# AdaLN gated-scan mixer, gated FFN and top-2 mixture of experts

A Trainium2 kernel in raw Bass, and a series of changes to it. Each change is traced through the code, then its result is given.

The first `nc.Block()` carries eight blocks of 512 tokens through a software pipeline: in step `r` the engines start block `r` on the normalisation and gated scan, run the FFN of block `r - 2`, and route block `r - 3`. Steps 4 to 7 run as two turns of a `Fori`, so counts are written with `q.v` and `q.half`, and many buffers alternate by `q.par`. For each routed block Pool scatters every token row twice into the DRAM buffer `routed`, eight indirect DMAs that count 16 each on `scattered[q.par]`. The second block pads each expert's rows in `routed`, loads tiles of 128 rows, applies the experts to 71 of them, and adds the results into `out` with accumulating indirect DMAs. Semaphores order all engines by hand, and SBUF is laid out by explicit offsets, with a kept region of `keep` bytes above `top_at`.

## The inputs

The reference program's inputs, by name, type and shape:

~~~text
L0_attn_x: float32 [2, 2048, 256]
L0_attn_rms_mix_w: float32 [256]
L0_attn_rms_ffn_w: float32 [256]
L0_attn_Wg: float32 [256, 256]
L0_attn_bg: float32 [256]
L0_attn_Wv: float32 [256, 256]
L0_attn_bv: float32 [256]
L0_attn_Wd: float32 [256, 256]
L0_attn_bd: float32 [256]
L0_attn_W_gate: float32 [768, 256]
L0_attn_W_up: float32 [768, 256]
L0_attn_W_out: float32 [256, 768]
L0_ffn_router_w: float32 [256, 8]
L0_ffn_w1: float32 [8, 256, 704]
L0_ffn_v1: float32 [8, 256, 704]
L0_ffn_w2: float32 [8, 704, 256]
L0_ffn_bias: float32 [256]
L0_c: float32 [2, 256]
L0_wmod: float32 [256, 1536]
~~~

## The kernel

This version passes the check below. Parts that the changes do not touch are left out, as marked.

~~~python
from contextlib import ExitStack
import numpy as np
import concourse.bass as bass
from concourse import mybir
P = 128
B, S, D = 2, 2048, 256
T = B * S
KD = D // P
BLK = 512
TPB = BLK // P
NBLK = T // BLK
FA = 768
KFA = FA // P
E, F, TOPK = 8, 704, 2
KF = -(-F // P)
F_LAST = F - (KF - 1) * P
FH = F // 2
ROW = D + E + 1
REGION = T + P
ROWS = E * REGION + P
MOE_TILES = (TOPK * T + E * (P - 1)) // P
PAD_TILE = MOE_TILES
EXPW = KD * 2 * F + KF * D
EPS_LN, EPS_RMS = 1e-5, 1e-6
ALU = mybir.AluOpType
ACT = mybir.ActivationFunctionType
AX = mybir.AxisListType
F32, F32R = mybir.dt.float32, mybir.dt.float32r
BF16, I32, U32 = mybir.dt.bfloat16, mybir.dt.int32, mybir.dt.uint32
C_ID, C_TRI, C_IOTA, C_OFF, C_TOK, C_PAD = 0, P, 2 * P, 2 * P + TPB * E, 2 * P + TPB * E + E, 2 * P + TPB * E + E + B * TPB
C_TILE = C_PAD + 1
C_N = C_TILE + 1
V_BIAS, V_MIX, V_FFN, V_N = 0, 3 * KD, 4 * KD, 5 * KD
M_S1, M_A1, M_S2, M_A2, M_GBB, M_N = 0, 1, 2, 3, 4, 5
def constants():
# ... lines 36 to 39 left out
    c[:, C_IOTA:C_IOTA + TPB * E] = np.tile(np.arange(E), TPB)
# ... lines 41 to 48 left out
    def __init__(self, n, turn=None):
        self.n, self.turn = n, turn
        self.par = n % 2
        self.v = n if turn is None else turn * 2 + n
        self.half = n // 2 if turn is None else turn + n // 2
    def near(self, d):
        return Block512(self.n + d, self.turn)
# ... lines 56 to 63 left out
def adaln_moe_kernel(nc, x, gvd_t, gu_t, out_t, vecs, cond_t, wmod, bias, router, w13, w2, consts, out):
    RING = 5
    ring = ring_plan(RING)
    ctx = ExitStack()
    base = (nc.sbuf_base + 63) // 64 * 64
    place = [base + E * EXPW * 4]
    def at(name, shape, dt, offset=None):
        size = int(np.prod(shape[1:])) * (2 if dt == BF16 else 4)
        if offset is None:
            offset = place[0]
            place[0] = (offset + size + 31) // 32 * 32
        return nc.alloc_sbuf_tensor_at(name, shape, dt, offset=offset)
    with ctx:
        def sem(name):
            return ctx.enter_context(nc.semaphore(name))
        RES = 1
        experts = at("experts", [P, E * EXPW], F32, base)
        keep = ((C_N + B * 2 * D + P + E + ROW + 2) * 4 + 6 * 32 + 31) // 32 * 32
        top_at = nc.sbuf_usable_end // 32 * 32 - keep
        place[0] = top_at
        cn = at("cn", [P, C_N], F32)
        gates = at("gates", [P, B, 2, D], F32)
        tab = at("tab", [P, P], I32)
        counts_i = at("counts_i", [P, E], I32)
        pad_rows = at("pad_rows", [P, ROW], F32)
        g_mark = at("g_mark", [P, 2], F32)
        place[0] = base + E * EXPW * 4
        x_moe = at("x_moe", [P, 2, ROW], F32)
        xT_moe = at("xT_moe", [P, 2, KD, P], F32)
        gelu_moe = at("gelu_moe", [P, 2, FH], F32)
        hid_moe = at("hid_moe", [P, F], F32)
        hidT_moe = at("hidT_moe", [P, KF, P], F32)
        y_moe = at("y_moe", [P, 2, 2, D], F32)
        gate_moe = at("gate_moe", [P, 2, 4], F32)
        tok_moe = at("tok_moe", [P, 2, 1], I32)
        assert place[0] <= top_at
        place[0] = base
        gvd_raw = at("gvd_raw", [P, KD, 3 * D], F32)
        assert place[0] <= base + RES * EXPW * 4
        place[0] = base + RES * EXPW * 4
        gvd_hi, gvd_lo = (at(f"gvd_{s}", [P, KD, 3 * D], F32R) for s in ("hi", "lo"))
        gu_hi, gu_lo = (at(f"gu_{s}", [P, KD, 2 * FA], F32R) for s in ("hi", "lo"))
        out_hi, out_lo = (at(f"out_{s}", [P, KFA, D], F32R) for s in ("hi", "lo"))
        hid_at = place[0]
        hid_hi, hid_lo = (at(f"hid_{s}", [P, KFA, BLK], F32R) for s in ("hi", "lo"))
        gu_raw = at("gu_raw", [P, KD, 2 * FA], F32, hid_at)
        wmod_sb = at("wmod_sb", [P, KD, 6 * D], F32, hid_at + KD * 2 * FA * 4)
        assert hid_at + 2 * KD * 2 * FA * 4 <= place[0]
        xnT_hi, xnT_lo = (at(f"xnT_{s}", [P, KD, BLK], F32R) for s in ("hi", "lo"))
        xn2T_hi, xn2T_lo = (at(f"xn2T_{s}", [P, KD, BLK], F32R) for s in ("hi", "lo"))
        mod = at("mod", [P, B, M_N, D], F32)
        x_sb = at("x_sb", [P, TPB, D], F32)
        x_again = at("x_again", [P, TPB, D], F32)
        h_sb = at("h_sb", [P, 2, TPB, D], F32)
        xa_sb = at("xa_sb", [P, 2, TPB, D], F32)
        g_raw = at("g_raw", [P, B * 2 * D], F32, place[0])
        xo_sb = at("xo_sb", [P, TPB, D], F32)
        xn_sb = at("xn_sb", [P, TPB, D], F32)
        sg_sb = at("sg_sb", [P, KD, BLK], F32)
        tv_sb = at("tv_sb", [P, KD, BLK], F32)
        dec_sb = at("dec_sb", [P, KD, BLK], F32)
        sig_sb = at("sig_sb", [P, 2, BLK], F32)
        gg_sb = at("gg_sb", [P, 2, BLK], F32)
        hf_sb = at("hf_sb", [P, 2, BLK], F32)
        rows = at("rows", [P, 2, TPB, ROW], F32)
        ct_rep = at("ct_rep", [P, KD * B, P], F32, place[0])
        hT_sb = at("hT_sb", [P, KD, BLK], F32)
        squares = at("squares", [P, TPB, D], F32)
        squares2 = at("squares2", [P, TPB, D], F32)
        vec = at("vec", [P, V_N], F32)
        rw_sb = at("rw_sb", [P, KD, E], F32)
        bias_row = at("bias_row", [P, D], F32)
        ct = at("ct", [P, KD, B], F32)
        ct_sig = at("ct_sig", [P, KD, B], F32)
        carry = at("carry", [P, B, KD], F32)
        tri = at("tri", [P, P], BF16)
        ones = at("ones", [P, P], BF16)
        ones_f = at("ones_f", [P, E], F32)
        minus_half = at("minus_half", [P, TPB], F32)
        stats = at("stats", [P, TPB, 6], F32)
        mv = at("mv", [P, TPB, 2], F32)
        ve = at("ve", [P, TPB], F32)
        rstd = at("rstd", [P, TPB], F32)
        ssq = at("ssq", [P, TPB], F32)
        ms = at("ms", [P, TPB], F32)
        rms = at("rms", [P, TPB], F32)
        ssq2 = at("ssq2", [P, TPB], F32)
        ms2 = at("ms2", [P, TPB], F32)
        rms2 = at("rms2", [P, TPB], F32)
# ... lines 153 to 158 left out
        ee = at("ee", [P, TPB, E], F32)
        pp = at("pp", [P, TPB, E], F32)
        top = at("top", [P, TPB, E], F32)
        top_i = at("top_i", [P, TPB, E], U32)
        top_f = at("top_f", [P, TPB, 2], F32)
        hot = at("hot", [P, 2, TPB, E], F32)
        chosen = at("chosen", [P, TPB, E], F32)
        chosen_b = at("chosen_b", [P, TPB, E], BF16)
        seen = at("seen", [P, E], F32)
# ... lines 168 to 172 left out
        slot_i = at("slot_i", [P, 2, 2, TPB], I32)
        tok_f = at("tok_f", [P, B, TPB], F32)
        counts = at("counts", [P, E], F32)
        tiles_i = at("tiles_i", [P, E], I32)
        tiles_f = at("tiles_f", [P, E], F32)
        tiles_end = at("tiles_end", [P, E], F32)
        step_e = at("step_e", [P, E], F32)
        passed = at("passed", [P, E], F32)
        jump = at("jump", [P, E], F32)
        turn_mark = at("turn_mark", [P, 1], F32)
        tcol = at("tcol", [P, 2], F32)
        tcol2 = at("tcol2", [P, 3], F32)
        assert place[0] <= top_at, place[0] - top_at
        out_raw = h_sb
        ident = cn[:, C_ID:C_ID + P]
        ps = ctx.enter_context(nc.psum_tensor("ps", [P, 8, BLK], F32))
        tp = [ps[:, RING, :], ps[:, RING + 1, :]]
        rt = ps[:, RING + 2, :]
        logits = rt[:, 0:TPB * E].rearrange("p (i e) -> p i e", e=E)
        ranks = rt[:, 64:64 + TPB * E].rearrange("p (i e) -> p i e", e=E)
        total = rt[:, 128:128 + E]
        routed = nc.dram_tensor("routed", [ROWS, ROW], F32, kind="Internal").ap()
        xf = x.rearrange("b s d -> (b s) d")
        consts_in, mod_in, raw_in = sem("consts_in"), sem("mod_in"), [sem(f"raw_in{n}") for n in range(3)]
        small_ready = sem("small_ready")
        cond_sig, cond_act, cond_rep = sem("cond_sig"), sem("cond_act"), sem("cond_rep")
        mod_mm, mod_rows = sem("mod_mm"), sem("mod_rows")
# ... lines 200 to 202 left out
        bn, aggr, var_eps, rstd_r = sem("bn"), sem("aggr"), sem("var_eps"), sem("rstd_r")
        xh, h_scaled, h_ready = sem("xh"), sem("h_scaled"), sem("h_ready")
        ssq_r, ms_r, rms_r, xn_r = sem("ssq_r"), sem("ms_r"), sem("rms_r"), sem("xn_r")
        xnT_t, xnT_h, xnT_l = sem("xnT_t"), sem("xnT_h"), sem("xnT_l")
        gvd_mm, gvd_act = sem("gvd_mm"), sem("gvd_act")
        xs_r, dec_r, scanned, carried = sem("xs_r"), sem("dec_r"), sem("scanned"), sem("carried")
        sT_t, xa_r = sem("sT_t"), sem("xa_r")
        ssq2_r, ms2_r, rms2_r, xn2_r = sem("ssq2_r"), sem("ms2_r"), sem("rms2_r"), sem("xn2_r")
        xn2T_t, xn2T_h, xn2T_l = sem("xn2T_t"), sem("xn2T_h"), sem("xn2T_l")
        gu_mm = sem("gu_mm")
# ... lines 213 to 221 left out
        route, chosen_r, slots_r = sem("route"), sem("chosen_r"), sem("slots_r")
        scattered = [sem("scattered0"), sem("scattered1")]
        total_mm, tabs, tab_t = sem("total_mm"), sem("tabs"), sem("tab_t")
        TABS = 10
        slot_steps = sem("slot_steps")
        pads_out = sem("pads_out")
        freed = {"gvd": (gvd_act, 3 * KD), "out": (xo_r, 2)}
        def bank(kind, q, k):
            return ps[:, ring[kind, q.n, k][0], :]
        def wait_bank(eng, kind, q, k):
            last = ring[kind, q.n, k][1]
            if last is None:
                return
            lk, ln, i = last
# ... lines 236 to 243 left out
                          w13[e].rearrange("(k p) n -> p k n", p=P)).then_inc(experts_in, 16)
            o += KD * 2 * F
            eng.dma_start(experts[:, o:o + (KF - 1) * D].rearrange("p (k n) -> p k n", k=KF - 1),
                          w2[e, 0:(KF - 1) * P, :].rearrange("(k p) n -> p k n", p=P)).then_inc(experts_in, 16)
            eng.dma_start(experts[0:F_LAST, o + (KF - 1) * D:o + KF * D],
                          w2[e, (KF - 1) * P:F, :]).then_inc(experts_in, 16)
        def mark(g):
            g.tensor_tensor(g_mark[:, 0:1], cn[:, 0:1], cn[:, 0:1], ALU.add)
        def f32(ap):
            return ap.bitcast(F32)
        def body(step, stages):
            for r in range(4):
                step(r, None)
            with stages.Fori(0, 2, 1) as turn:
                step(4, turn)
                step(5, turn)
            for r in range(8, NBLK + 3):
                step(r, None)
        with nc.Block() as block:
            @block.sync
            def _(sp):
                def load_x(q):
                    if q.n >= 1:
                        sp.wait_ge(xh, q.v)
                    sp.dma_start(x_sb[:], xf[bass.ds(q.half * BLK + q.par * S, BLK), :]
                                 .rearrange("(i p) d -> p i d", p=P)).then_inc(x_in, 16)
                def load_x_again(q):
                    if q.n >= 1:
                        sp.wait_ge(base_out, q.v * 16)
                    sp.dma_start(x_again[:], xf[bass.ds(q.half * BLK + q.par * S, BLK), :]
                                 .rearrange("(i p) d -> p i d", p=P)).then_inc(x_again_in, 16)
                def store_base(q):
                    sp.wait_ge(base_r, q.v + 1)
                    sp.dma_start(out[bass.ds(q.half * BLK + q.par * S, BLK), :]
                                 .rearrange("(i p) d -> p i d", p=P), x_again[:]).then_inc(base_out, 16)
                sp.dma_start(ct[:], cond_t).then_inc(mod_in, 16)
                sp.dma_start(wmod_sb[:], wmod.rearrange("(k p) n -> p k n", p=P)).then_inc(mod_in, 16)
                sp.dma_start(cn[:], consts).then_inc(consts_in, 16)
                sp.dma_start(vec[:], vecs).then_inc(consts_in, 16)
                sp.dma_start(bias_row[:], bias.partition_broadcast(P)).then_inc(consts_in, 16)
# ... lines 284 to 294 left out
                def step(r, turn):
                    q = Block512(r, turn)
                    if r >= 3:
                        load_x_again(q.near(-3))
                    if r + 1 < NBLK:
                        load_x(q.near(1))
                    if r >= 3:
                        store_base(q.near(-3))
# ... lines 303 to 305 left out
            def _(pe):
                def three(dst, a_hi, a_lo, b_hi, b_lo, first, last):
                    pe.matmul(dst, a_hi, b_hi, start=first, stop=False)
                    pe.matmul(dst, a_lo, b_hi, start=False, stop=False)
                    return pe.matmul(dst, a_hi, b_lo, start=False, stop=last)
# ... lines 311 to 318 left out
                def xn_transposes(q):
                    pe.wait_ge(xn_r, q.v + 1)
                    for c in range(KD):
                        if q.n >= 1:
                            pe.wait_ge(xa_r, q.v * 2 - 1 + c)
                        for i in range(TPB):
                            mm = pe.transpose(tp[c][:, i * P:(i + 1) * P], xn_sb[:, i, c * P:(c + 1) * P], ident)
# ... lines 326 to 395 left out
                def rank_tokens(q):
                    pe.wait_ge(chosen_r, q.v + 1)
                    for i in range(TPB):
                        pe.matmul(ranks[:, i, :], tri[:], chosen_b[:, i, :], start=True, stop=False)
# ... lines 400 to 403 left out
                def step(r, turn):
                    q = Block512(r, turn)
                    last, routing, ffn = q.near(-1), q.near(-3), q.near(-2)
                    for m in range(KFA):
                        if 2 <= r < NBLK + 2:
                            gate_up(ffn, m)
                        if m == 0 and r >= 3:
                            h2_transposes(routing)
                        if m == 1 and r >= 3:
                            router_logits(routing)
                        if m == 2 and 1 <= r <= NBLK:
                            state_transposes(last)
                        if m == 3 and r < NBLK:
                            xn_transposes(q)
                        if m == 4 and r >= 3:
                            rank_tokens(routing)
                    if 2 <= r < NBLK + 2:
                        ffn_out(ffn, 0)
                    if 1 <= r <= NBLK:
                        xn2_transposes(last)
                    if 2 <= r < NBLK + 2:
                        ffn_out(ffn, 1)
                    if r < NBLK:
                        gvd(q)
# ... lines 428 to 431 left out
                pe.wait_ge(slots_r, NBLK)
                pe.matmul(total, ones[:], seen_b[:], start=True, stop=True).then_inc(total_mm, 1)
                pe.wait_ge(tabs, TABS)
                pe.transpose(tp[0][0:3, 0:P], tcol2[:], ident).then_inc(tab_t, 1)
            @block.scalar
            def _(act):
# ... lines 438 to 445 left out
                for k in range(KD):
                    i = act.activation(gu_hi[:, k, :], gu_raw[:, k, :], ACT.Identity, scale=vec[:, V_FFN + k:V_FFN + k + 1])
                i.then_inc(w_hi, 1)
                act.wait_ge(raw_in[2], 16)
                act.activation(out_hi[:].rearrange("p k n -> p (k n)"),
                               out_raw[:].rearrange("p a i d -> p (a i d)")[:, 0:KFA * D], ACT.Identity).then_inc(w_hi, 1)
                def square_sums(q, squares, src, ready, count, dst, done):
                    act.wait_ge(ready, count)
                    for i in range(TPB):
                        a = act.activation(squares[:, i, :], src[:, i, :], ACT.Square, accum_out=dst[:, i:i + 1])
                    a.then_inc(done, 1)
                def front(q):
                    if q.n >= 1:
                        act.wait_ge(ms_r, q.v)
                    square_sums(q, squares, h_sb[:, q.par], h_ready, q.v + 1, ssq, ssq_r)
                def xn_hi(q):
                    for c in range(KD):
                        act.wait_ge(xnT_t, q.v * KD + c + 1)
                        if c == 0 and q.n >= 1:
                            act.wait_ge(gvd_mm, q.v * 3 * KD)
                        act.activation(xnT_hi[:, c, :], tp[c], ACT.Copy).then_inc(xnT_h, 1)
                def gvd_activations(q):
                    for n in range(3 * KD):
# ... lines 469 to 472 left out
                        if q.n >= 1 and kind == 1:
                            act.wait_ge(scanned, (q.v - 1) * KD + c + 1)
                        dst = (sg_sb, tv_sb, dec_sb)[kind]
                        act.activation(dst[:, c, :], bank("gvd", q, n), (ACT.Sigmoid, ACT.Tanh, ACT.Sigmoid)[kind],
                                       bias=vec[:, V_BIAS + kind * KD + c:V_BIAS + kind * KD + c + 1]).then_inc(gvd_act, 1)
                def middle(q):
                    if q.n >= 1:
                        act.wait_ge(ms2_r, q.v)
                    square_sums(q, squares2, xa_sb[:, q.par], xa_r, 2 * q.v + 2, ssq2, ssq2_r)
                def xn2_hi(q):
                    for c in range(KD):
                        act.wait_ge(xn2T_t, q.v * KD + c + 1)
                        if c == 0 and q.n >= 1:
                            act.wait_ge(gu_mm, q.v * 2 * KFA)
                        act.activation(xn2T_hi[:, c, :], tp[c], ACT.Copy).then_inc(xn2T_h, 1)
                def gate_sigmoid(q, m):
                    act.wait_ge(gu_mm, q.v * 2 * KFA + 2 * m + 1)
                    if q.n >= 1 or m >= 2:
                        act.wait_ge(gg_r, q.v * KFA + m - 1)
                    act.activation(sig_sb[:, m % 2, :], bank("gu", q, 2 * m), ACT.Sigmoid).then_inc(sig_r, 1)
                def hidden_hi(q, m):
                    act.wait_ge(hf_r, q.v * KFA + m + 1)
                    if m == 0 and q.n >= 1:
                        act.wait_ge(out_mm, q.v * 2)
                    act.activation(hid_hi[:, m, :], hf_sb[:, m % 2, :], ACT.Copy).then_inc(hid_h, 1)
# ... lines 498 to 503 left out
                def router_exp(q):
                    act.wait_ge(z_r, q.v + 1)
                    act.activation(ee[:], zz[:], ACT.Exp).then_inc(exp_r, 1)
                def step(r, turn):
                    q = Block512(r, turn)
                    last, routing, ffn = q.near(-1), q.near(-3), q.near(-2)
                    if r < NBLK and r < 2:
                        front(q)
                    for m in range(KFA):
                        if 2 <= r < NBLK + 2:
                            gate_sigmoid(ffn, m)
                        if m == 1 and r >= 3:
                            h2_copy(routing)
                        if 2 <= r < NBLK + 2 and m >= 1:
                            hidden_hi(ffn, m - 1)
                        if m == 2 and r >= 3:
                            router_exp(routing)
                        if m == 1 and 2 <= r < NBLK:
                            front(q)
                        if m == 3 and 1 <= r <= NBLK:
                            middle(last)
                        if m == 4 and r < NBLK:
                            xn_hi(q)
                    if 2 <= r < NBLK + 2:
                        hidden_hi(ffn, KFA - 1)
                    if 1 <= r <= NBLK:
                        xn2_hi(last)
                    if r < NBLK:
                        gvd_activations(q)
                body(step, act)
            @block.vector
            def _(v):
                def chain(counter, at_value):
                    n = [0]
                    def link(i):
                        n[0] += 1
                        i.then_inc(counter, 1)
                        v.wait_ge(counter, at_value + n[0])
                    return link
# ... lines 543 to 547 left out
                v.memset(seen_b[:], 0.0)
                v.memset(pad_rows[:], 0.0).then_inc(small_ready, 1)
                v.wait_ge(consts_in, 64)
                v.tensor_copy(tri[:], cn[:, C_TRI:C_TRI + P])
                v.tensor_copy(tok_f[:].rearrange("p b i -> p (b i)"), cn[:, C_TOK:C_TOK + B * TPB]).then_inc(small_ready, 1)
                v.wait_ge(small_ready, 2)
                v.tensor_copy(pad_rows[:, ROW - 1:ROW], cn[:, C_PAD:C_PAD + 1]).then_inc(small_ready, 1)
                v.wait_ge(cond_sig, 1)
                v.tensor_tensor(ct_sig[:], ct[:], ct_sig[:], ALU.mult).then_inc(cond_act, 1)
# ... lines 557 to 570 left out
                v.wait_ge(mod_rows, 1)
                v.scalar_tensor_tensor(gf, g_raw[:], -1.0, g_raw[:], ALU.mult, ALU.max).then_inc(mod_rows, 1)
                v.tensor_scalar(g_raw[:], g_raw[:], 0.0, 2.0, ALU.is_ge, ALU.mult).then_inc(mod_rows, 1)
                v.wait_ge(mod_rows, 3)
                v.tensor_scalar(gf, gf, 0.25, None, ALU.max).then_inc(mod_rows, 1)
                v.wait_ge(mod_rows, 4)
                v.scalar_tensor_tensor(gf, g_raw[:], -1.0, gf, ALU.add, ALU.mult).then_inc(mod_rows, 1)
                v.wait_ge(mod_rows, 5)
                for b in range(B):
                    i = v.tensor_tensor(mod[:, b, M_GBB, :], gates[:, b, 1, :], bias_row[:], ALU.mult)
                i.then_inc(mod_rows, 1)
                def row(b, m):
                    return mod[:, b, m, :].unsqueeze(1).to_broadcast([P, TPB, D])
                def front(q):
                    v.wait_ge(x_in, (q.v + 1) * 16)
                    for i in range(TPB):
                        v.bn_stats(stats[:, i, :], x_sb[:, i, :]).then_inc(bn, 1)
                    v.wait_ge(bn, (q.v + 1) * TPB)
                    v.memset(turn_mark[:], 0.0)
                    for i in range(TPB):
                        v.bn_aggr(mv[:, i, :], stats[:, i, :]).then_inc(aggr, 1)
                    v.wait_ge(aggr, (q.v + 1) * TPB)
                    v.tensor_scalar(ve[:], mv[:, :, 1], EPS_LN, None, ALU.add).then_inc(var_eps, 1)
                    v.wait_ge(rstd_r, q.v + 1)
                    for i in range(TPB):
                        a = v.tensor_scalar(h_sb[:, q.par, i, :], x_sb[:, i, :], mv[:, i, 0:1], rstd[:, i:i + 1],
                                            ALU.subtract, ALU.mult)
                    a.then_inc(xh, 1)
                    v.wait_ge(xh, q.v + 1)
                    v.tensor_tensor(h_sb[:, q.par], h_sb[:, q.par], row(q.par, M_A1), ALU.mult).then_inc(h_scaled, 1)
                def mean_square(q, src, ready, dst, done):
                    v.wait_ge(ready, q.v + 1)
                    v.tensor_scalar(dst[:], src[:], 1.0 / D, EPS_RMS, ALU.mult, ALU.add).then_inc(done, 1)
                def xn(q):
                    mean_square(q, ssq, ssq_r, ms, ms_r)
# ... lines 606 to 611 left out
                def xn_lo(q):
                    for c in range(KD):
                        v.wait_ge(xnT_h, q.v * KD + c + 1)
                        v.tensor_tensor(xnT_lo[:, c, :], tp[c], f32(xnT_hi[:, c, :]), ALU.subtract).then_inc(xnT_l, 1)
                def scan(q):
# ... lines 617 to 625 left out
                    for c in range(KD):
                        v.wait_ge(scanned, q.v * KD + c + 1)
                        v.tensor_copy(carry[:, q.par, c:c + 1], sg_sb[:, c, BLK - 1:BLK]).then_inc(carried, 1)
                def add_state(q):
                    for u in range(2):
                        v.wait_ge(sT_t, q.v * 2 + u + 1)
                        t = slice(2 * u, 2 * u + 2)
                        v.tensor_tensor(xa_sb[:, q.par, t, :], tp[u].rearrange("p (i d) -> p i d", d=D),
                                        h_sb[:, q.par, t, :], ALU.add).then_inc(xa_r, 1)
                def xn2(q):
                    mean_square(q, ssq2, ssq2_r, ms2, ms2_r)
# ... lines 637 to 641 left out
                def xn2_lo(q):
                    for c in range(KD):
                        v.wait_ge(xn2T_h, q.v * KD + c + 1)
                        v.tensor_tensor(xn2T_lo[:, c, :], tp[c], f32(xn2T_hi[:, c, :]), ALU.subtract).then_inc(xn2T_l, 1)
                def hidden(q, m):
                    v.wait_ge(sig_r, q.v * KFA + m + 1)
                    v.tensor_tensor(gg_sb[:, m % 2, :], bank("gu", q, 2 * m), sig_sb[:, m % 2, :], ALU.mult).then_inc(gg_r, 1)
                    v.wait_ge(gu_mm, q.v * 2 * KFA + 2 * m + 2)
                    if q.n >= 1 or m >= 2:
                        v.wait_ge(hid_l, q.v * KFA + m - 1)
                    v.wait_ge(gg_r, q.v * KFA + m + 1)
                    v.tensor_tensor(hf_sb[:, m % 2, :], bank("gu", q, 2 * m + 1), gg_sb[:, m % 2, :], ALU.mult).then_inc(hf_r, 1)
                def add_ffn(q):
                    if q.n >= 1:
                        v.wait_ge(x1_r, q.v)
                    for u in range(2):
                        v.wait_ge(out_mm, q.v * 2 + u + 1)
                        t = slice(2 * u, 2 * u + 2)
                        v.tensor_tensor(xo_sb[:, t, :], bank("out", q, u).rearrange("p (i d) -> p i d", d=D),
                                        xa_sb[:, q.par, t, :], ALU.add).then_inc(xo_r, 1)
                def gate_xo(q):
                    v.wait_ge(xo_r, (q.v + 1) * 2)
                    v.tensor_tensor(xo_sb[:], xo_sb[:], gates[:, q.par, 0, :].unsqueeze(1).to_broadcast([P, TPB, D]),
                                    ALU.mult).then_inc(xg_r, 1)
                def norm2(q):
# ... lines 667 to 670 left out
                    v.memset(turn_mark[:], 0.0)
                    for i in range(TPB):
                        v.bn_aggr(mv2[:, i, :], stats2[:, i, :]).then_inc(aggr2, 1)
                    v.wait_ge(aggr2, (q.v + 1) * TPB)
                    v.tensor_scalar(ve2[:], mv2[:, :, 1], EPS_LN, None, ALU.add).then_inc(var_eps2, 1)
                    v.wait_ge(rstd2_r, q.v + 1)
                    if q.n >= 2 or q.turn is not None:
                        v.wait_ge(scattered[q.par], q.half * 32 * TPB)
                    for i in range(TPB):
                        a = v.tensor_scalar(rows[:, q.par, i, 0:D], x_again[:, i, :], mv2[:, i, 0:1], rstd2[:, i:i + 1],
                                            ALU.subtract, ALU.mult)
                    a.then_inc(xh2, 1)
                    v.wait_ge(xh2, q.v + 1)
                    r = rows[:, q.par, :, 0:D]
                    v.tensor_tensor(r, r, row(q.par, M_A2), ALU.mult).then_inc(h2_scaled, 1)
                ROUTE = 11
                def top2(q):
                    v.wait_ge(logit_mm, q.v + 1)
                    link = chain(route, q.v * ROUTE)
                    link(v.tensor_reduce(mx[:], logits, AX.X, ALU.max))
                    v.tensor_tensor(zz[:], logits, mx[:].unsqueeze(2).to_broadcast([P, TPB, E]), ALU.subtract).then_inc(z_r, 1)
                    v.wait_ge(exp_r, q.v + 1)
                    link(v.tensor_reduce(mx[:], ee[:], AX.X, ALU.add))
                    link(v.reciprocal(mx[:], mx[:]))
                    link(v.tensor_tensor(pp[:], ee[:], mx[:].unsqueeze(2).to_broadcast([P, TPB, E]), ALU.mult))
                    v.tensor_copy(rows[:, q.par, :, D + E], tok_f[:, q.par, :])
                    for i in range(TPB):
                        a = v.max(top[:, i, :], pp[:, i, :])
                    link(a)
                    v.tensor_scalar(tok_f[:, q.par, :], tok_f[:, q.par, :], float(BLK), None, ALU.add)
                    for i in range(TPB):
                        a = v.max_index(top_i[:, i, :], top[:, i, :], pp[:, i, :])
                    link(a)
                    link(v.tensor_copy(top_f[:], top_i[:, :, 0:2]))
                    iota = cn[:, C_IOTA:C_IOTA + TPB * E].rearrange("p (i e) -> p i e", e=E)
                    for k in range(2):
                        link(v.tensor_tensor(hot[:, k], iota, top_f[:, :, k:k + 1].to_broadcast([P, TPB, E]), ALU.is_equal))
                    link(v.tensor_tensor(chosen[:], hot[:, 0], hot[:, 1], ALU.add))
                    link(v.tensor_copy(chosen_b[:], chosen[:]))
                    v.tensor_tensor(rows[:, q.par, :, D:D + E], chosen[:], pp[:], ALU.mult).then_inc(chosen_r, 1)
                SLOT = 5
                def slots(q):
                    v.wait_ge(rank_mm, q.v + 1)
                    link = chain(slot_steps, q.v * SLOT)
                    link(v.tensor_tensor(pos[:], ranks, cn[:, C_OFF:C_OFF + E].unsqueeze(1).to_broadcast([P, TPB, E]), ALU.add))
                    for k in range(2):
                        i = v.tensor_tensor(pos_k[:, k], pos[:], hot[:, k], ALU.mult)
                    link(i)
                    link(v.tensor_reduce(slot_f[:], pos_k[:], AX.X, ALU.add))
                    if q.n >= 2 or q.turn is not None:
                        v.wait_ge(scattered[q.par], q.half * 32 * TPB)
                    v.tensor_copy(slot_i[:, q.par], slot_f[:])
                    link(v.tensor_reduce(seen_add[:], chosen[:].rearrange("p i e -> p e i"), AX.X, ALU.add))
                    link(v.tensor_tensor(seen[:], seen[:], seen_add[:], ALU.add))
                    v.tensor_copy(seen_b[:], seen[:]).then_inc(slots_r, 1)
                def step(r, turn):
                    q = Block512(r, turn)
                    last, routing, ffn = q.near(-1), q.near(-3), q.near(-2)
                    if r >= 3:
                        gate_xo(routing)
                    if r >= 3:
                        norm2(routing)
                    if r < NBLK:
                        front(q)
                    for m in range(KFA):
                        if 2 <= r < NBLK + 2:
                            hidden(ffn, m)
                        if m == 1 and r >= 3:
                            top2(routing)
                        if m == 1 and r < NBLK:
                            xn(q)
                        if m == 3 and 1 <= r <= NBLK:
                            add_state(last)
                        if m == 4 and r < NBLK:
                            xn_lo(q)
                        if m == 4 and 1 <= r <= NBLK:
                            xn2(last)
                        if m == 5 and r >= 3:
                            slots(routing)
                    if 1 <= r <= NBLK:
                        xn2_lo(last)
                    if 2 <= r < NBLK + 2:
                        add_ffn(ffn)
                    if r < NBLK:
                        scan(q)
# ... lines 756 to 794 left out
            def _(g):
                def power(dst, src):
                    return g.tensor_tensor(dst[:], src[:], minus_half[:], ALU.pow)
                def row(b, m):
                    return mod[:, b, m, :].unsqueeze(1).to_broadcast([P, TPB, D])
                def front(q):
                    g.wait_ge(var_eps, q.v + 1)
                    power(rstd, ve).then_inc(rstd_r, 1)
                    g.wait_ge(h_scaled, q.v + 1)
                    g.tensor_tensor(h_sb[:, q.par], h_sb[:, q.par], row(q.par, M_S1), ALU.add).then_inc(h_ready, 1)
                def rms1(q):
                    g.wait_ge(ms_r, q.v + 1)
                    power(rms, ms).then_inc(rms_r, 1)
                def rms_2(q):
                    g.wait_ge(ms2_r, q.v + 1)
                    power(rms2, ms2).then_inc(rms2_r, 1)
                def gated_value(q):
                    for c in range(KD):
                        g.wait_ge(gvd_act, q.v * 3 * KD + 3 * c + 2)
                        g.tensor_tensor(tv_sb[:, c, :], sg_sb[:, c, :], tv_sb[:, c, :], ALU.mult).then_inc(xs_r, 1)
                def hidden_lo(q, m):
                    g.wait_ge(hid_h, q.v * KFA + m + 1)
                    g.tensor_tensor(hid_lo[:, m, :], hf_sb[:, m % 2, :], f32(hid_hi[:, m, :]), ALU.subtract).then_inc(hid_l, 1)
                def late(q):
# ... lines 819 to 823 left out
                    g.wait_ge(h2_scaled, q.v + 1)
                    r = rows[:, q.par, :, 0:D]
                    g.tensor_tensor(r, r, row(q.par, M_S2), ALU.add).then_inc(h2_ready, 1)
                    g.wait_ge(x1_r, q.v + 1)
                    g.tensor_tensor(x_again[:], x_again[:], row(q.par, M_GBB), ALU.add).then_inc(base_r, 1)
                def scatter(q):
                    g.wait_ge(slots_r, q.v + 1)
                    mark(g)
                    for i in range(TPB):
                        for k in range(2):
                            g.indirect_dma_start(routed, bass.IndirectOffsetOnAxis(ap=slot_i[:, q.par, k, i:i + 1], axis=0),
                                                 rows[:, q.par, i, :], None)\
                                .then_inc(scattered[q.par], 16)
                def step(r, turn):
                    q = Block512(r, turn)
                    last, routing, ffn = q.near(-1), q.near(-3), q.near(-2)
                    if r >= 3:
                        late(routing)
                    if r < NBLK:
                        front(q)
                    for m in range(KFA):
                        if 2 <= r < NBLK + 2:
                            hidden_lo(ffn, m)
                        if m == 0 and r < NBLK:
                            rms1(q)
                        if m == 3 and 1 <= r <= NBLK:
                            rms_2(last)
                    if r >= 3:
                        scatter(routing)
                    if r < NBLK:
                        gated_value(q)
                g.wait_ge(small_ready, 1)
                g.wait_ge(mod_rows, 6)
                body(step, g)
                for b in range(2):
                    g.wait_ge(scattered[b], NBLK // 2 * 32 * TPB)
        rows_in = [sem("rows_in0"), sem("rows_in1")]
        xT_t, xT_c, a_mm, b_mm, gelu_r, hid_r = (sem(n) for n in ("xT_t", "xT_c", "a_mm", "b_mm", "gelu_r", "hid_r"))
        hidT_t, hidT_c0, hidT_c1, y_mm, y_r = (sem(n) for n in ("hidT_t", "hidT_c0", "hidT_c1", "y_mm", "y_r"))
        gate_steps, gates_r, y_sum, added = sem("gate_steps"), sem("gates_r"), sem("y_sum"), sem("added")
        TAB_EXPERT, TAB_ROW, TAB_LOADED = 0, 1, 2
        PS_Y, PS_HT, PS_XT = 4, 5, 7
        y_ps, xT_ps = ps[:, PS_Y, 0:D], ps[:, PS_XT, 0:KD * P]
        class Tile:
            def __init__(self, n, turn=None):
                self.n, self.turn, self.par = n, turn, n % 2
                self.v = n if turn is None else turn * 2 + n
                self.half = n // 2 if turn is None else turn + n // 2
            def near(self, d):
                return Tile(self.n + d, self.turn)
        def tiles(engine, first, step, last):
            first(Tile(0))
            step(Tile(1))
            step(Tile(2))
            with engine.Fori(0, (MOE_TILES - 3) // 2, 1) as turn:
                step(Tile(3, turn))
                step(Tile(4, turn))
            last(Tile(MOE_TILES - 1))
        assert (MOE_TILES - 3) % 2 == 0
        def entry(eng, which, t, top):
            return eng.value_load(tab[which:which + 1, bass.ds(t.v, 1)], min_val=0, max_val=top)
        with nc.Block() as block:
            @block.sync
            def _(sp):
                def load_rows(t):
                    row = entry(sp, TAB_ROW, t, E * REGION)
                    if t.n >= 2:
                        sp.wait_ge(gates_r, t.v - 1)
                        sp.wait_ge(xT_t, t.v - 1)
                    sp.dma_start(x_moe[:, t.par, :], routed[bass.ds(row, P), :]).then_inc(rows_in[t.par], 16)
                for e in range(E):
                    n = sp.value_load(counts_i[0:1, e:e + 1], min_val=0, max_val=T)
                    sp.dma_start(routed[bass.ds(n + e * REGION, P), :], pad_rows[:]).then_inc(pads_out, 16)
                sp.dma_start(routed[E * REGION:ROWS, :], pad_rows[:]).then_inc(pads_out, 16)
                sp.dma_start(out[T:T + P, :], pad_rows[:, 0:D]).then_inc(pads_out, 16)
                sp.wait_ge(pads_out, (E + 2) * 16)
                load_rows(Tile(0))
                load_rows(Tile(1))
                for e in range(RES, E):
                    load_expert(sp, e)
                load_rows(Tile(2))
                load_rows(Tile(3))
# ... lines 906 to 909 left out
            def _(pe):
                def x_transposes(t):
                    pe.wait_ge(rows_in[t.par], t.half * 16 + 16)
                    if t.n >= 1:
                        pe.wait_ge(xT_c, t.v)
# ... lines 915 to 960 left out
                def step(t):
                    first_products(t)
                    second_product(t.near(-1))
                    x_transposes(t.near(1))
                    hid_transposes(t)
# ... lines 966 to 984 left out
                def first(t):
                    copy_xT(t)
                    step(t)
                def step(t):
                    gelu(t)
                    copy_xT(t.near(1))
                    copy_hidT(t)
                tiles(act, first, step, lambda t: None)
            @block.vector
            def _(v):
                def take_gates(t):
                    e = entry(v, TAB_EXPERT, t, E - 1)
                    g, tok = gate_moe[:, t.par, :], x_moe[:, t.par, D + E:D + E + 1]
                    v.wait_ge(rows_in[t.par], t.half * 16 + 16)
                    v.tensor_scalar(g[:, 1:2], tok, float(S), None, ALU.is_ge)
                    v.tensor_copy(g[:, 0:1], x_moe[:, t.par, bass.ds(e + D, 1)]).then_inc(gate_steps, 1)
# ... lines 1001 to 1014 left out
                def gate_y(t):
# ... lines 1016 to 1019 left out
                    for b in range(B):
                        i = v.scalar_tensor_tensor(y_moe[:, t.par, b, :], y_ps, gate_moe[:, t.par, 3 - b:4 - b],
                                                   gates[:, b, 1, :], ALU.mult, ALU.mult)
                    i.then_inc(y_r, 1)
                def copy_hidT(t):
                    v.wait_ge(hidT_t, t.v + 1)
                    v.tensor_copy(hidT_moe[:, 4, :], ps[:, PS_HT + 1, 0:P])
                    v.tensor_copy(hidT_moe[0:F_LAST, 5, :], ps[0:F_LAST, PS_HT + 1, P:2 * P]).then_inc(hidT_c1, 1)
                def first(t):
                    take_gates(t)
                    multiply(t)
                    copy_hidT(t)
                def step(t):
                    take_gates(t)
                    multiply(t)
                    gate_y(t.near(-1))
                    copy_hidT(t)
                tiles(v, first, step, gate_y)
            @block.gpsimd
            def _(g):
                def add_rows(t):
                    g.wait_ge(y_r, t.v + 1)
                    g.tensor_tensor(y_moe[:, t.par, 0, :], y_moe[:, t.par, 0, :], y_moe[:, t.par, 1, :], ALU.add)\
                        .then_inc(y_sum, 1)
                    g.wait_ge(y_sum, t.v + 1)
                    if t.n >= 1:
                        g.wait_ge(added, t.v * 16)
                    mark(g)
                    g.indirect_dma_start(out, bass.IndirectOffsetOnAxis(ap=tok_moe[:, t.par, :], axis=0),
                                         y_moe[:, t.par, 0, :], None,
                                         compute_op=ALU.add).then_inc(added, 16)
                tiles(g, add_rows, add_rows, lambda t: None)
                g.wait_ge(added, MOE_TILES * 16)
def kernel(**inputs):
    import concourse.bacc as bacc
    from concourse.bass_utils import run_bass_kernel_spmd
# ... lines 1056 to 1074 left out
    args = [nc.dram_tensor(k, v.shape, mybir.dt.from_np(v.dtype), kind="ExternalInput").ap() for k, v in arrays.items()]
    out = nc.dram_tensor("out_rows", (T + P, D), F32, kind="ExternalOutput").ap()
# ... lines 1077 to 1080 left out
~~~

## The check

Each version is built for the chip and then run in the instruction-level simulator with its race detector on. The run must end, and the outputs must be finite and agree with the reference within bounds. A version can fail by a data race (a PSUM bank conflict among them), a semaphore race, a deadlock, NaN or inf, wrong values, a read of memory that it has not written, or a refusal by the build. The simulator fills memory that was never written with NaN and refuses most reads of bytes that still belong to an earlier tile.

## Change 1, to the kernel above

~~~diff
--- before.py
+++ after.py
@@ -78,7 +78,7 @@
             return ctx.enter_context(nc.semaphore(name))
         RES = 1
         experts = at("experts", [P, E * EXPW], F32, base)
-        keep = ((C_N + B * 2 * D + P + E + ROW + 2) * 4 + 6 * 32 + 31) // 32 * 32
+        keep = ((C_N + B * 2 * D + P + E + ROW) * 4 + 5 * 32 + 31) // 32 * 32
         top_at = nc.sbuf_usable_end // 32 * 32 - keep
         place[0] = top_at
         cn = at("cn", [P, C_N], F32)
@@ -86,7 +86,6 @@
         tab = at("tab", [P, P], I32)
         counts_i = at("counts_i", [P, E], I32)
         pad_rows = at("pad_rows", [P, ROW], F32)
-        g_mark = at("g_mark", [P, 2], F32)
         place[0] = base + E * EXPW * 4
         x_moe = at("x_moe", [P, 2, ROW], F32)
         xT_moe = at("xT_moe", [P, 2, KD, P], F32)
@@ -116,7 +115,6 @@
         x_again = at("x_again", [P, TPB, D], F32)
         h_sb = at("h_sb", [P, 2, TPB, D], F32)
         xa_sb = at("xa_sb", [P, 2, TPB, D], F32)
-        g_raw = at("g_raw", [P, B * 2 * D], F32, place[0])
         xo_sb = at("xo_sb", [P, TPB, D], F32)
         xn_sb = at("xn_sb", [P, TPB, D], F32)
         sg_sb = at("sg_sb", [P, KD, BLK], F32)
@@ -126,15 +124,15 @@
         gg_sb = at("gg_sb", [P, 2, BLK], F32)
         hf_sb = at("hf_sb", [P, 2, BLK], F32)
         rows = at("rows", [P, 2, TPB, ROW], F32)
-        ct_rep = at("ct_rep", [P, KD * B, P], F32, place[0])
         hT_sb = at("hT_sb", [P, KD, BLK], F32)
-        squares = at("squares", [P, TPB, D], F32)
-        squares2 = at("squares2", [P, TPB, D], F32)
+        junk = at("junk", [P, D], F32)
         vec = at("vec", [P, V_N], F32)
         rw_sb = at("rw_sb", [P, KD, E], F32)
         bias_row = at("bias_row", [P, D], F32)
         ct = at("ct", [P, KD, B], F32)
         ct_sig = at("ct_sig", [P, KD, B], F32)
+        ct_rep = at("ct_rep", [P, KD * B, P], F32)
+        g_raw = at("g_raw", [P, B * 2 * D], F32)
         carry = at("carry", [P, B, KD], F32)
         tri = at("tri", [P, P], BF16)
         ones = at("ones", [P, P], BF16)
@@ -182,7 +180,7 @@
         turn_mark = at("turn_mark", [P, 1], F32)
         tcol = at("tcol", [P, 2], F32)
         tcol2 = at("tcol2", [P, 3], F32)
-        assert place[0] <= top_at, place[0] - top_at
+        assert place[0] <= top_at
         out_raw = h_sb
         ident = cn[:, C_ID:C_ID + P]
         ps = ctx.enter_context(nc.psum_tensor("ps", [P, 8, BLK], F32))
@@ -247,8 +245,6 @@
                           w2[e, 0:(KF - 1) * P, :].rearrange("(k p) n -> p k n", p=P)).then_inc(experts_in, 16)
             eng.dma_start(experts[0:F_LAST, o + (KF - 1) * D:o + KF * D],
                           w2[e, (KF - 1) * P:F, :]).then_inc(experts_in, 16)
-        def mark(g):
-            g.tensor_tensor(g_mark[:, 0:1], cn[:, 0:1], cn[:, 0:1], ALU.add)
         def f32(ap):
             return ap.bitcast(F32)
         def body(step, stages):
@@ -449,15 +445,15 @@
                 act.wait_ge(raw_in[2], 16)
                 act.activation(out_hi[:].rearrange("p k n -> p (k n)"),
                                out_raw[:].rearrange("p a i d -> p (a i d)")[:, 0:KFA * D], ACT.Identity).then_inc(w_hi, 1)
-                def square_sums(q, squares, src, ready, count, dst, done):
+                def square_sums(q, src, ready, count, dst, done):
                     act.wait_ge(ready, count)
                     for i in range(TPB):
-                        a = act.activation(squares[:, i, :], src[:, i, :], ACT.Square, accum_out=dst[:, i:i + 1])
+                        a = act.activation(junk[:], src[:, i, :], ACT.Square, accum_out=dst[:, i:i + 1])
                     a.then_inc(done, 1)
                 def front(q):
                     if q.n >= 1:
                         act.wait_ge(ms_r, q.v)
-                    square_sums(q, squares, h_sb[:, q.par], h_ready, q.v + 1, ssq, ssq_r)
+                    square_sums(q, h_sb[:, q.par], h_ready, q.v + 1, ssq, ssq_r)
                 def xn_hi(q):
                     for c in range(KD):
                         act.wait_ge(xnT_t, q.v * KD + c + 1)
@@ -478,7 +474,7 @@
                 def middle(q):
                     if q.n >= 1:
                         act.wait_ge(ms2_r, q.v)
-                    square_sums(q, squares2, xa_sb[:, q.par], xa_r, 2 * q.v + 2, ssq2, ssq2_r)
+                    square_sums(q, xa_sb[:, q.par], xa_r, 2 * q.v + 2, ssq2, ssq2_r)
                 def xn2_hi(q):
                     for c in range(KD):
                         act.wait_ge(xn2T_t, q.v * KD + c + 1)
@@ -828,7 +824,6 @@
                     g.tensor_tensor(x_again[:], x_again[:], row(q.par, M_GBB), ALU.add).then_inc(base_r, 1)
                 def scatter(q):
                     g.wait_ge(slots_r, q.v + 1)
-                    mark(g)
                     for i in range(TPB):
                         for k in range(2):
                             g.indirect_dma_start(routed, bass.IndirectOffsetOnAxis(ap=slot_i[:, q.par, k, i:i + 1], axis=0),
@@ -1044,7 +1039,6 @@
                     g.wait_ge(y_sum, t.v + 1)
                     if t.n >= 1:
                         g.wait_ge(added, t.v * 16)
-                    mark(g)
                     g.indirect_dma_start(out, bass.IndirectOffsetOnAxis(ap=tok_moe[:, t.par, :], axis=0),
                                          y_moe[:, t.par, 0, :], None,
                                          compute_op=ALU.add).then_inc(added, 16)
~~~

The change replaces `squares` and `squares2` with a shared one-row `junk` buffer, gives `ct_rep` and `g_raw` their own space, and removes `g_mark`, `mark` and their share of `keep`. Two things are to be checked: whether all the Scalar engine's writes into `junk` are safely ordered, and whether the indirect DMAs in `scatter` and `add_rows` stay ordered after their waits without `mark`.

`square_sums` issues `TPB` = 4 activations, and each has `junk[:]` as its output, the same 256 floats per partition. Only the last carries `a.then_inc(done, 1)`, and the loop holds no wait. In block 0 `front` skips the wait on `ms_r` and passes the one on `h_ready`. The activation for i = 0 then writes `junk`, and the one for i = 1 writes it again with only issue order between them. The Trainium skill's page "ScalarE: Activation LUTs" states that back-to-back ACTIVATEs overlap by about 93 ns, so the first need not have finished. This is an unsynchronised write after write. The name `junk` exists only in the added lines, which never read it, and the sums go to separate columns of `ssq`, so a chip's values would not be harmed.

`mark` wrote `g_mark[:, 0:1]` and carried no `then_inc`. `scatter` keeps `g.wait_ge(slots_r, q.v + 1)`, and `add_rows` keeps its waits on `y_sum` and `added`, so no edge is lost there. The data race stands at the second activation of `square_sums`.

Verdict: it fails with a data race.

Result: the version failed with a data race.

~~~text
RaceCondition: Single-core race (core 0)
WRITE(junk_93) without proper synchronization with prior op WRITE(junk_93) which is Activation instruction #7, but this WRITE is only synchronized with Activation instructions through #6.
Prior Instruction I-2027 : ACT Activation wait:S[h_ready]>=1 out=[dt.float32@junk_93_set:[[256, 128], [1, 256]], dt.float32@ssq_110_set:[[4, 128], [1, 1]]] in=[dt.float32@h_sb_81_set:[[2048, 128], [1, 256]], 0, 1, 0] func=ActivationFunctionType.Square 
Current Instruction I-2028 : ACT Activation out=[dt.float32@junk_93_set:[[256, 128], [1, 256]], dt.float32@ssq_110_set+1:[[4, 128], [1, 1]]] in=[dt.float32@h_sb_81_set+256:[[2048, 128], [1, 256]], 0, 1, 0] func=ActivationFunctionType.Square 
~~~

## Change 2, to the kernel above

~~~diff
--- before.py
+++ after.py
@@ -674,8 +674,8 @@
                     v.wait_ge(aggr2, (q.v + 1) * TPB)
                     v.tensor_scalar(ve2[:], mv2[:, :, 1], EPS_LN, None, ALU.add).then_inc(var_eps2, 1)
                     v.wait_ge(rstd2_r, q.v + 1)
-                    if q.n >= 2 or q.turn is not None:
-                        v.wait_ge(scattered[q.par], q.half * 32 * TPB)
+                    if q.n >= 1:
+                        v.wait_ge(scattered[q.par], q.half * 32 * TPB + 16)
                     for i in range(TPB):
                         a = v.tensor_scalar(rows[:, q.par, i, 0:D], x_again[:, i, :], mv2[:, i, 0:1], rstd2[:, i:i + 1],
                                             ALU.subtract, ALU.mult)
@@ -852,7 +852,9 @@
                         scatter(routing)
                     if r < NBLK:
                         gated_value(q)
-                g.wait_ge(small_ready, 1)
+                g.wait_ge(small_ready, 3)
+                g.dma_start(routed[E * REGION:ROWS, :], pad_rows[:]).then_inc(scattered[0], 16)
+                g.dma_start(out[T:T + P, :], pad_rows[:, 0:D]).then_inc(scattered[1], 16)
                 g.wait_ge(mod_rows, 6)
                 body(step, g)
                 for b in range(2):
~~~

The change adds two Pool DMAs from `pad_rows` that increment `scattered[0]` and `scattered[1]`, and raises the wait in `norm2` by 16. Two things are to be checked: whether the wait in `slots` ensures that earlier scatters have finished reading `slot_i`, and whether Pool's closing waits on `scattered` ensure that every write to `routed` has landed before the second block.

One `scatter` issues 4 × 2 DMAs of 16, so 128 counts per block, and each new pad DMA adds 16. Before a block with `q.half` = h, its semaphore can collect 128h + 16. `slots` asks only for 128h, which one missing DMA would still allow. In the same Vector step, however, `norm2(routing)` comes earlier and waits for `q.half * 32 * TPB + 16`, the full sum. The block's own scatters need `slots_r`, which `slots` raises later. Earlier scatters of that parity have therefore finished with `slot_i[:, q.par]`, and the first place holds.

The total on `scattered[0]` is 16 + 4 × 128 = 528, while Pool closes with `g.wait_ge(scattered[b], NBLK // 2 * 32 * TPB)`, which is 512. The highest printed wait on it before that is `norm2` of block 6, at 3 × 128 + 16 = 400. Block 6 then adds eight DMAs, and 512 needs only seven of them. They share one semaphore and finish independently, so the missing one may be the first or the last. The wait is ambiguous, a semaphore race, and one scatter may still be writing `routed` when it passes. `scattered[1]` has the same shortfall, but the loop meets `b` = 0 first.

Verdict: it fails with a semaphore race.

Result: the version failed with a semaphore race.

~~~text
SemaphoreRace: Pool (I-4398) waits for semaphore $173 scattered0 >= 512, which can be met by Pool (I-4340) (incremented it to 416), Pool (I-4343) (incremented it to 432), Pool (I-4346) (incremented it to 448), Pool (I-4349) (incremented it to 464), Pool (I-4352) (incremented it to 480), Pool (I-4355) (incremented it to 496), Pool (I-4358) (incremented it to 512) and also by Pool (I-4343) (incremented it to 432), Pool (I-4346) (incremented it to 448), Pool (I-4349) (incremented it to 464), Pool (I-4352) (incremented it to 480), Pool (I-4355) (incremented it to 496), Pool (I-4358) (incremented it to 512), Pool (I-4361) (incremented it to 528): on hardware the wait may pass after either.
~~~

## Change 3, to the kernel above

~~~diff
--- before.py
+++ after.py
@@ -78,7 +78,7 @@
             return ctx.enter_context(nc.semaphore(name))
         RES = 1
         experts = at("experts", [P, E * EXPW], F32, base)
-        keep = ((C_N + B * 2 * D + P + E + ROW + 2) * 4 + 6 * 32 + 31) // 32 * 32
+        keep = ((C_N + B * 2 * D + P + E + ROW) * 4 + 5 * 32 + 31) // 32 * 32
         top_at = nc.sbuf_usable_end // 32 * 32 - keep
         place[0] = top_at
         cn = at("cn", [P, C_N], F32)
@@ -674,8 +674,8 @@
                     v.wait_ge(aggr2, (q.v + 1) * TPB)
                     v.tensor_scalar(ve2[:], mv2[:, :, 1], EPS_LN, None, ALU.add).then_inc(var_eps2, 1)
                     v.wait_ge(rstd2_r, q.v + 1)
-                    if q.n >= 2 or q.turn is not None:
-                        v.wait_ge(scattered[q.par], q.half * 32 * TPB)
+                    if q.n >= 1:
+                        v.wait_ge(scattered[q.par], q.half * 32 * TPB + 16)
                     for i in range(TPB):
                         a = v.tensor_scalar(rows[:, q.par, i, 0:D], x_again[:, i, :], mv2[:, i, 0:1], rstd2[:, i:i + 1],
                                             ALU.subtract, ALU.mult)
@@ -717,8 +717,8 @@
                         i = v.tensor_tensor(pos_k[:, k], pos[:], hot[:, k], ALU.mult)
                     link(i)
                     link(v.tensor_reduce(slot_f[:], pos_k[:], AX.X, ALU.add))
-                    if q.n >= 2 or q.turn is not None:
-                        v.wait_ge(scattered[q.par], q.half * 32 * TPB)
+                    if q.n >= 1:
+                        v.wait_ge(scattered[q.par], q.half * 32 * TPB + 16)
                     v.tensor_copy(slot_i[:, q.par], slot_f[:])
                     link(v.tensor_reduce(seen_add[:], chosen[:].rearrange("p i e -> p e i"), AX.X, ALU.add))
                     link(v.tensor_tensor(seen[:], seen[:], seen_add[:], ALU.add))
@@ -852,11 +852,13 @@
                         scatter(routing)
                     if r < NBLK:
                         gated_value(q)
-                g.wait_ge(small_ready, 1)
+                g.wait_ge(small_ready, 3)
+                g.dma_start(routed[E * REGION:ROWS, :], pad_rows[:]).then_inc(scattered[0], 16)
+                g.dma_start(out[T:T + P, :], pad_rows[:, 0:D]).then_inc(scattered[1], 16)
                 g.wait_ge(mod_rows, 6)
                 body(step, g)
                 for b in range(2):
-                    g.wait_ge(scattered[b], NBLK // 2 * 32 * TPB)
+                    g.wait_ge(scattered[b], NBLK // 2 * 32 * TPB + 16)
         rows_in = [sem("rows_in0"), sem("rows_in1")]
         xT_t, xT_c, a_mm, b_mm, gelu_r, hid_r = (sem(n) for n in ("xT_t", "xT_c", "a_mm", "b_mm", "gelu_r", "hid_r"))
         hidT_t, hidT_c0, hidT_c1, y_mm, y_r = (sem(n) for n in ("hidT_t", "hidT_c0", "hidT_c1", "y_mm", "y_r"))
@@ -894,9 +896,7 @@
                 for e in range(E):
                     n = sp.value_load(counts_i[0:1, e:e + 1], min_val=0, max_val=T)
                     sp.dma_start(routed[bass.ds(n + e * REGION, P), :], pad_rows[:]).then_inc(pads_out, 16)
-                sp.dma_start(routed[E * REGION:ROWS, :], pad_rows[:]).then_inc(pads_out, 16)
-                sp.dma_start(out[T:T + P, :], pad_rows[:, 0:D]).then_inc(pads_out, 16)
-                sp.wait_ge(pads_out, (E + 2) * 16)
+                sp.wait_ge(pads_out, E * 16)
                 load_rows(Tile(0))
                 load_rows(Tile(1))
                 for e in range(RES, E):
~~~

The change moves the tail writes of `routed` and `out` from the sync engine to Pool, counts them in every `scattered` wait, and takes the share of `g_mark` out of `keep`. Two things are to be checked: whether `g_mark` still lies inside usable SBUF above `top_at`, and whether each `scattered` wait is reached only when the pad write and all scatters it covers have landed.

Above `top_at`, `cn` takes 306 × 4 = 1224 bytes, rounded to 1248; `gates` 4096, `tab` 512 and `counts_i` 32 bring the offset to 5888. `pad_rows` takes 1060 bytes, rounded to offset 6976, and `g_mark` ends at 6984. The new `keep` is (1731 × 4 + 160 + 31) // 32 * 32 = 7104. `g_mark` ends 120 bytes inside the region, so it is backed.

Pool issues the pad DMAs after `small_ready` reaches 3, the count that follows the last Vector write to `pad_rows`. Each semaphore thus gets 16, then 128 per block of its parity. `norm2` and `slots` of a block with `q.half` = h wait for 128h + 16: 16 for block 1, 144 for blocks 2 and 3, 400 for blocks 6 and 7. That block's own scatters need its `slots_r`, raised after both waits, so the number is everything issued so far.

The closing wait asks for 4 × 128 + 16 = 528, the whole total, so both tails and all scatters have landed. In the second block `sp.wait_ge(pads_out, E * 16)` matches the eight DMAs left there.

Verdict: it passes the check.

Result: the version passed the check.

## Change 4, to the kernel above

~~~diff
--- before.py
+++ after.py
@@ -683,7 +683,7 @@
                     v.wait_ge(xh2, q.v + 1)
                     r = rows[:, q.par, :, 0:D]
                     v.tensor_tensor(r, r, row(q.par, M_A2), ALU.mult).then_inc(h2_scaled, 1)
-                ROUTE = 11
+                ROUTE = 10 + 2 * TPB
                 def top2(q):
                     v.wait_ge(logit_mm, q.v + 1)
                     link = chain(route, q.v * ROUTE)
@@ -693,21 +693,19 @@
                     link(v.tensor_reduce(mx[:], ee[:], AX.X, ALU.add))
                     link(v.reciprocal(mx[:], mx[:]))
                     link(v.tensor_tensor(pp[:], ee[:], mx[:].unsqueeze(2).to_broadcast([P, TPB, E]), ALU.mult))
-                    v.tensor_copy(rows[:, q.par, :, D + E], tok_f[:, q.par, :])
-                    for i in range(TPB):
-                        a = v.max(top[:, i, :], pp[:, i, :])
-                    link(a)
-                    v.tensor_scalar(tok_f[:, q.par, :], tok_f[:, q.par, :], float(BLK), None, ALU.add)
-                    for i in range(TPB):
-                        a = v.max_index(top_i[:, i, :], top[:, i, :], pp[:, i, :])
-                    link(a)
+                    for i in range(TPB):
+                        link(v.max(top[:, i, :], pp[:, i, :]))
+                    for i in range(TPB):
+                        link(v.max_index(top_i[:, i, :], top[:, i, :], pp[:, i, :]))
                     link(v.tensor_copy(top_f[:], top_i[:, :, 0:2]))
                     iota = cn[:, C_IOTA:C_IOTA + TPB * E].rearrange("p (i e) -> p i e", e=E)
                     for k in range(2):
                         link(v.tensor_tensor(hot[:, k], iota, top_f[:, :, k:k + 1].to_broadcast([P, TPB, E]), ALU.is_equal))
                     link(v.tensor_tensor(chosen[:], hot[:, 0], hot[:, 1], ALU.add))
                     link(v.tensor_copy(chosen_b[:], chosen[:]))
-                    v.tensor_tensor(rows[:, q.par, :, D:D + E], chosen[:], pp[:], ALU.mult).then_inc(chosen_r, 1)
+                    v.tensor_tensor(rows[:, q.par, :, D:D + E], chosen[:], pp[:], ALU.mult)
+                    v.tensor_copy(rows[:, q.par, :, D + E], tok_f[:, q.par, :]).then_inc(chosen_r, 1)
+                    v.tensor_scalar(tok_f[:, q.par, :], tok_f[:, q.par, :], float(BLK), None, ALU.add).then_inc(route, 1)
                 SLOT = 5
                 def slots(q):
                     v.wait_ge(rank_mm, q.v + 1)
~~~

The change links every `max` and `max_index` separately, moves the `tok_f` copy and update to the end of `top2`, and sets `ROUTE` to `10 + 2 * TPB`. Two things are to be checked: whether the increments of `route` in each block equal `ROUTE`, and whether `tok_f` is copied into `rows` before its update and that update lands before its next read.

In `top2` the links up to `pp` number four: the two reductions into `mx`, the reciprocal and the product. The two loops now link `TPB` = 4 instructions each, eight in all. `top_f`, two `hot`, `chosen` and `chosen_b` add five, making 17, and the update of `tok_f` carries `.then_inc(route, 1)` as the 18th. `ROUTE` is 10 + 8 = 18. A link waits for `q.v * ROUTE` plus its own position; the first link of block 1 waits for 19, which is exactly what has been issued. Every wait thus asks for the full count.

The copy of `tok_f[:, q.par, :]` into `rows` stands directly before the update. The Trainium skill's page "PSUM — Partial Sum Buffer" states that the Vector queue is strict FIFO. The copy is issued first, and the update must read the same elements and pass the ALU pipeline before it writes, so the old token numbers likely reach `rows`, though no wait stands between the two.

The next read of that half of `tok_f` is two blocks later. Between them the first link of the following block waits past the 18th increment, so the update has landed.

Verdict: it passes the check.

Result: the version passed the check.

## Change 5, to the kernel above

~~~diff
--- before.py
+++ after.py
@@ -828,11 +828,10 @@
                     g.tensor_tensor(x_again[:], x_again[:], row(q.par, M_GBB), ALU.add).then_inc(base_r, 1)
                 def scatter(q):
                     g.wait_ge(slots_r, q.v + 1)
-                    mark(g)
                     for i in range(TPB):
                         for k in range(2):
                             g.indirect_dma_start(routed, bass.IndirectOffsetOnAxis(ap=slot_i[:, q.par, k, i:i + 1], axis=0),
-                                                 rows[:, q.par, i, :], None)\
+                                                 rows[:, q.par, i, :], None, bounds_check=ROWS - 1, oob_is_err=True)\
                                 .then_inc(scattered[q.par], 16)
                 def step(r, turn):
                     q = Block512(r, turn)
@@ -1044,9 +1043,8 @@
                     g.wait_ge(y_sum, t.v + 1)
                     if t.n >= 1:
                         g.wait_ge(added, t.v * 16)
-                    mark(g)
                     g.indirect_dma_start(out, bass.IndirectOffsetOnAxis(ap=tok_moe[:, t.par, :], axis=0),
-                                         y_moe[:, t.par, 0, :], None,
+                                         y_moe[:, t.par, 0, :], None, bounds_check=T + P - 1, oob_is_err=True,
                                          compute_op=ALU.add).then_inc(added, 16)
                 tiles(g, add_rows, add_rows, lambda t: None)
                 g.wait_ge(added, MOE_TILES * 16)
~~~

The change removes the `mark` calls before the indirect DMAs in `scatter` and `add_rows` and gives those DMAs a `bounds_check` with `oob_is_err=True`. Two things are to be checked: whether every index in `slot_i` and `tok_moe` lies within its stated bound, and whether each indirect DMA remains ordered after the waits and Pool work that precede it.

`routed` has `ROWS` = 8 × 4224 + 128 = 33920 rows, and `bounds_check=ROWS - 1` names its last row. The sync engine pads expert e at `n + e * REGION` with n at most `T` = 4096, so an expert's tokens fill rows below that point; the highest slot is 7 × 4224 + 4095 = 33663. `out` has `T + P` = 4224 rows, and `T + P - 1` = 4223 is its last. An index past either bound would already leave the tensor in the kernel above, whose index lines are untouched and which passes the check. The bounds reject no index in use.

`mark` writes `g_mark[:, 0:1]` from `cn` and increments nothing, so no semaphore wait depended on it. The Trainium skill's "GPSIMD Engine Reference" adds that consecutive Pool instructions are no barrier between the Q7 cores, so a bare one fenced nothing. `scatter` keeps its wait on `slots_r`, which Vector raises after writing `slot_i` and waiting on later linked instructions. `add_rows` keeps `g.wait_ge(y_sum, t.v + 1)` for Pool's own sum and `g.wait_ge(added, t.v * 16)` for the preceding accumulate. The order of each DMA is unchanged.

Verdict: it passes the check.

Result: the version passed the check.

## Change 6, on top of change 3

~~~diff
--- before.py
+++ after.py
@@ -78,7 +78,7 @@
             return ctx.enter_context(nc.semaphore(name))
         RES = 1
         experts = at("experts", [P, E * EXPW], F32, base)
-        keep = ((C_N + B * 2 * D + P + E + ROW) * 4 + 5 * 32 + 31) // 32 * 32
+        keep = ((C_N + B * 2 * D + P + E + ROW + 2) * 4 + 6 * 32 + 31) // 32 * 32
         top_at = nc.sbuf_usable_end // 32 * 32 - keep
         place[0] = top_at
         cn = at("cn", [P, C_N], F32)
@@ -717,8 +717,8 @@
                         i = v.tensor_tensor(pos_k[:, k], pos[:], hot[:, k], ALU.mult)
                     link(i)
                     link(v.tensor_reduce(slot_f[:], pos_k[:], AX.X, ALU.add))
-                    if q.n >= 1:
-                        v.wait_ge(scattered[q.par], q.half * 32 * TPB + 16)
+                    if q.n >= 2 or q.turn is not None:
+                        v.wait_ge(scattered[q.par], q.half * 32 * TPB)
                     v.tensor_copy(slot_i[:, q.par], slot_f[:])
                     link(v.tensor_reduce(seen_add[:], chosen[:].rearrange("p i e -> p e i"), AX.X, ALU.add))
                     link(v.tensor_tensor(seen[:], seen[:], seen_add[:], ALU.add))
~~~

The change restores the share of `g_mark` in `keep` and returns the wait in `slots` to its earlier condition and count, without the 16 of the pad write. Two things are to be checked: whether earlier scatters have finished reading `slot_i[:, q.par]` before `slots` overwrites it, and whether the buffers placed below `top_at` still fit with the larger `keep`.

Each semaphore of `scattered` gets 16 from Pool's pad DMA and 4 × 2 × 16 = 128 per block of its parity. For a block with `q.half` = h, `slots` now waits for 128h, one DMA short of the 128h + 16 issued. In the Vector `step`, `norm2(routing)` stands before the loop that reaches `slots(routing)` at m = 5, and it still waits for `q.half * 32 * TPB + 16`. For block 2 that is 144, which is the pad write and all eight scatters of block 0. No scatter of the block itself can intervene, because `scatter` waits for the `slots_r` that `slots` raises afterwards. The lower wait is already met in full when it is reached, and the DMAs that read `slot_i[:, q.par]` are complete. Block 0 waits in neither place, and no scatter comes before it.

`keep` becomes (1733 × 4 + 192 + 31) // 32 * 32 = 7136, against 7104 in the version it starts from, so `top_at` sinks by 32 bytes. The `at` calls below it are the same calls as in the kernel first printed, which has the same 7136 and satisfies both asserts on `top_at`. Identical sizes and limit give the same fit.

Verdict: it passes the check.

Result: the version passed the check.

## Change 7, on top of change 3

~~~diff
--- before.py
+++ after.py
@@ -78,7 +78,7 @@
             return ctx.enter_context(nc.semaphore(name))
         RES = 1
         experts = at("experts", [P, E * EXPW], F32, base)
-        keep = ((C_N + B * 2 * D + P + E + ROW) * 4 + 5 * 32 + 31) // 32 * 32
+        keep = ((C_N + B * 2 * D + P + E + ROW + 2) * 4 + 6 * 32 + 31) // 32 * 32
         top_at = nc.sbuf_usable_end // 32 * 32 - keep
         place[0] = top_at
         cn = at("cn", [P, C_N], F32)
@@ -896,7 +896,9 @@
                 for e in range(E):
                     n = sp.value_load(counts_i[0:1, e:e + 1], min_val=0, max_val=T)
                     sp.dma_start(routed[bass.ds(n + e * REGION, P), :], pad_rows[:]).then_inc(pads_out, 16)
-                sp.wait_ge(pads_out, E * 16)
+                sp.dma_start(routed[E * REGION:ROWS, :], pad_rows[:]).then_inc(pads_out, 16)
+                sp.dma_start(out[T:T + P, :], pad_rows[:, 0:D]).then_inc(pads_out, 16)
+                sp.wait_ge(pads_out, (E + 2) * 16)
                 load_rows(Tile(0))
                 load_rows(Tile(1))
                 for e in range(RES, E):
@@ -1044,7 +1046,6 @@
                     g.wait_ge(y_sum, t.v + 1)
                     if t.n >= 1:
                         g.wait_ge(added, t.v * 16)
-                    mark(g)
                     g.indirect_dma_start(out, bass.IndirectOffsetOnAxis(ap=tok_moe[:, t.par, :], axis=0),
                                          y_moe[:, t.par, 0, :], None,
                                          compute_op=ALU.add).then_inc(added, 16)
~~~

The change restores the share of `g_mark` in `keep`, adds the sync engine's tail writes of `routed` and `out` beside Pool's, and removes `mark` from `add_rows`. Two things are to be checked: whether the repeated tail writes are ordered against every other access to those rows, and whether the accumulating DMA in `add_rows` stays ordered after its waits on `y_sum` and `added`.

Pool writes both tails in the first `nc.Block()` and closes it by waiting for 4 × 128 + 16 = 528 on each `scattered`, the total with the pad writes, so those have landed. The sync engine repeats them in the second block from the same `pad_rows`. The expert pads before them end at most at 7 × 4224 + 4096 + 128 = 33792, where the tail of `routed` begins, so they do not overlap it. `sp.wait_ge(pads_out, (E + 2) * 16)` asks for 160, all ten DMAs, before `load_rows(Tile(0))`. Pool's adds into `out` come later still: `take_gates` waits for `rows_in`, `gate_y` follows it on Vector and raises `y_r`, and `add_rows` waits for `y_r`. Every later access is ordered after the repeated writes.

In `add_rows` the Pool sum carries `y_sum`, and `g.wait_ge(y_sum, t.v + 1)` follows it. `g.wait_ge(added, t.v * 16)` asks for all earlier accumulates, so two never overlap. `mark` increments no semaphore and writes only `g_mark`, so both waits now stand directly before the DMA. The 71 tiles add 1136 to `added`, as `MOE_TILES * 16` requires.

Verdict: it passes the check.

Result: the version passed the check.
